# A change to a kernel

A Trainium2 kernel in raw Bass. Each change is traced through the code before it is run; then its result is given, and at the end why.

## The inputs

From the reference program:

~~~python
kernel_name = 'mk_gnn_preln_d2_gnn_r64_813fa7'
~~~

The reference program's inputs, by name, type and shape:

~~~text
x: float32 [100000, 128]
src: int32 [50000]
dst: int32 [50000]
edge_attr_16: float32 [50000, 16]
L0_gnn_Ws: float32 [3, 128, 128]
L0_gnn_att_src: float32 [3, 128]
L0_gnn_att_dst: float32 [3, 128]
L0_gnn_bias: float32 [3, 128]
L1_gnn_enc_w0: float32 [16, 128]
L1_gnn_enc_b0: float32 [128]
L1_gnn_w1_0: float32 [128, 256]
L1_gnn_b1_0: float32 [256]
L1_gnn_g0: float32 [256]
L1_gnn_be0: float32 [256]
L1_gnn_rm0: float32 [256]
L1_gnn_rv0: float32 [256]
L1_gnn_w2_0: float32 [256, 128]
L1_gnn_b2_0: float32 [128]
L1_gnn_enc_w: float32 [2, 16, 128]
L1_gnn_enc_b: float32 [2, 128]
L1_gnn_w1: float32 [2, 256, 256]
L1_gnn_b1: float32 [2, 256]
L1_gnn_g: float32 [2, 256]
L1_gnn_be: float32 [2, 256]
L1_gnn_rm: float32 [2, 256]
L1_gnn_rv: float32 [2, 256]
L1_gnn_w2: float32 [2, 256, 128]
L1_gnn_b2: float32 [2, 128]
~~~

## The kernel

This version passes the check below. Parts that the changes do not touch are left out, as marked.

~~~python
from contextlib import ExitStack
import concourse.bass as bass
from concourse import mybir
ALU = mybir.AluOpType
ACT = mybir.ActivationFunctionType
F32 = mybir.dt.float32
I32 = mybir.dt.int32
BF16 = mybir.dt.bfloat16
P = 128
J = 4
TN = P * J
U = 8
# ... lines 13 to 18 left out
C = 128
H = 256
DE = 16
EA = DE + 1
# ... lines 23 to 26 left out
def gnn_program(nc, x, src, dst, attr, Ws, a_src, a_dst, gat_b, enc_w0, enc_b0, w1_0, b1_0, g_0, be_0, rm_0,
# ... lines 28 to 33 left out
    R = -(-E // (P * U))
    R += 1 - R % 2
    ET = R * U
# ... lines 37 to 39 left out
    EB = ET // NB_
# ... lines 41 to 60 left out
    ind_d = dram("ind_d", (R, U, U * P))
# ... lines 62 to 64 left out
    with ExitStack() as ctx:
        def sb(name, shape, dt=F32):
            return ctx.enter_context(nc.sbuf_tensor(name, shape, dt))
        def sem(name):
            return ctx.enter_context(nc.semaphore(name))
        def sems(name, n):
            return [sem(f"{name}{k}") for k in range(n)]
        ps = [ctx.enter_context(nc.psum_tensor(f"ps{k}", [P, 512], F32)) for k in range(8)]
# ... lines 73 to 81 left out
        W = sb("W", [P, M, C])
# ... lines 83 to 85 left out
        ENC = sb("ENC", [EA, M, C])
        ENCT = sb("ENCT", [P, M, EA])
# ... lines 88 to 95 left out
        GB = sb("GB", [P, M, C])
        AR = sb("AR", [P, 2, M, C])
        VC = sb("VC", [P, 2 * M])
        VR = sb("VR", [P, 2 * M, C])
        rowI = sb("rowI", [EB, 3, NB_, P], I32)
        keys = sb("keys", [P, 6, ET])
# ... lines 102 to 111 left out
        s_w = sem("s_w")
        s_idx = sem("s_idx")
        s_pool = sem("s_pool")
        s_rowf, s_keys, s_enct, s_vc, s_setup, s_pe, s_dclr = [
            sem(n) for n in ["s_rowf", "s_keys", "s_enct", "s_vc", "s_setup", "s_pe", "s_dclr"]]
        s_v = sem("s_v")
        s_gate = sem("s_gate")
        s_need = sem("s_need")
        n_idx = [0]
        weight_loads = [
            (W[:, :, :], Ws.rearrange("m k c -> k m c")),
# ... lines 123 to 135 left out
        for m in range(M):
            weight_loads += [(GB[:, m, :], gat_b[m:m + 1, :].to_broadcast([P, C])),
# ... lines 138 to 145 left out
        aH = sb("aH", [P, 2, J, C])
        aT = sb("aT", [P, 2, 4, TN])
        aS = sb("aS", [P, 2, TN])
        aO = sb("aO", [P, 2, 2, J, C])
        aYG = sb("aYG", [P, 4, J, 2 * C])
# ... lines 151 to 156 left out
        a_mv, a_rs, a_nm, a_h, a_tp, a_tc, a_mm, a_sg, a_xT, a_bk, a_o, a_y, a_g, a_pv, a_bs = [
            sem(n) for n in ["a_mv", "a_rs", "a_nm", "a_h", "a_tp", "a_tc", "a_mm", "a_sg", "a_xT", "a_bk", "a_o",
# ... lines 159 to 173 left out
        bXs = sb("bXs", [P, 2, U, C])
        bXd_flat = sb("bXd", [P, 4 * U * C])
        bXd = bXd_flat[:, 0:4 * U * C].rearrange("p (s u c) -> p s u c", s=2, u=U)
        pXd = bXd_flat[:, 0:4 * U * C].rearrange("p (s u c) -> p s u c", s=4, u=U)
        bNE = sb("bNE", [P, U, P])
# ... lines 179 to 184 stand in the diff
        bOs = [bO, aT[:, 0, :, :].rearrange("p m n -> p (m n)")[:, 0:2 * U * C].rearrange("p (u c) -> p u c", u=U)]
        bGI = sb("bGI", [P, 2, 2, U], I32)
        bOI = sb("bOI", [P, 2, U], I32)
        bDT = sb("bDT", [P, 3, U])
# ... lines 189 to 194 left out
        bNR = sb("bNR", [P, U])
        bNG = sb("bNG", [P, U])
        RS = [(R + 1) // 2, R // 2]
        not_first, open_first, not_last_r, open_last_r = [aT[0:EB, 1, k, :] for k in range(4)]
# ... lines 199 to 215 stand in the diff
        ZV, ZP, ZA = 15, 12, 2
        l_in = sems("l_in", 2)
        l_ix = sems("l_ix", 2)
        l_xr = sems("l_xr", 2)
        l_st = sems("l_st", 2)
        (p_fe, p_fl, p_kt, p_A, p_dg, p_ag, p_ev, p_c, p_cw, p_ce, p_rw, p_z, p_sg, p_o, p_oi, p_dt, p_dc,
         p_y, p_bs, p_bs2, p_mv, p_ve, p_rs, p_nr, p_nn) = [sem(n) for n in [
             "p_fe", "p_fl", "p_kt", "p_A", "p_dg", "p_ag", "p_ev", "p_c", "p_cw", "p_ce", "p_rw", "p_z", "p_sg", "p_o",
             "p_oi", "p_dt", "p_dc", "p_y", "p_bs", "p_bs2", "p_mv", "p_ve", "p_rs", "p_nr", "p_nn"]]
        s_zero = sem("s_zero")
        s_eps = sem("s_eps")
        d_ix = sem("d_ix")
        d_c = sem("d_c")
        e_a = sem("e_a")
        dG = bO
        dS = bNE
# ... lines 232 to 237 left out
        d_at, d_k, d_gi, d_oi, d_t, d_s, d_acc, d_o = [
            sem(n) for n in ["d_at", "d_k", "d_gi", "d_oi", "d_t", "d_s", "d_acc", "d_o"]]
        fX = bXs
        fGI = sb("fGI", [P, 2, U], I32)
        fOI = sb("fOI", [P, 2, U], I32)
        f_gi = sem("f_gi")
        f_oi = sem("f_oi")
# ... lines 245 to 247 left out
        def message_rows(r):
            return msg_d[bass.ds(r * P, P), :].rearrange("p (u c) -> p u c", u=U)
# ... lines 250 to 254 left out
        eS = aO[:, 0, :, :, :]
# ... lines 256 to 259 left out
        eET = sb("eET", [KA, 2, TN], BF16)
        eZ = aT[:, 0, :, :].rearrange("p (k h) n -> p k h n", k=2)
        eO = aH
# ... lines 263 to 267 left out
        e_q = sem("e_q")
        e_s, e_tp, e_tc, e_z, e_zr, e_y, e_o, e_v = [
            sem(n) for n in ["e_s", "e_tp", "e_tc", "e_z", "e_zr", "e_y", "e_o", "e_v"]]
# ... lines 271 to 292 left out
        def inside(i):
            return not isinstance(i, int) or 0 <= i < R
        def past(i):
            return not isinstance(i, int) or i >= 0
# ... lines 297 to 299 left out
        def _(sp):
# ... lines 301 to 340 left out
            def h0_out(p):
                for k in range(2):
                    stores_before(a_sh, p, k)
                    sp.wait_ge(a_h, 2 * J * p + J * (k + 1))
                    sp.dma_start(tile_of(2 * p + k)(xh_d[:, C:2 * C]), aH[:, k, :, :]).then_inc(a_sh[k], 16)
# ... lines 346 to 351 left out
            def yg_out(p, q):
                for k in range(2):
                    set_stores_before(a_sy, p, q, k)
                    sp.wait_ge(a_g, 2 * J * p + J * (k + 1))
                    sp.dma_start(tile_of(2 * p + k)(yg_d), aYG[:, 2 * q + k, :, :]).then_inc(a_sy[2 * q + k], 16)
            def a_pair(p, q, n, first, last):
# ... lines 358 to 367 left out
                for m, (o, s) in enumerate(((x1_d, a_s1), (x2_d, a_s2))):
                    for k in range(2):
                        stores_before(s, p, k)
                        sp.wait_ge(a_o, 4 * p + 2 * m + k + 1)
                        sp.dma_start(tile_of(2 * p + k)(o), aO[:, k, m, :, :]).then_inc(s[k], 16)
# ... lines 373 to 385 left out
            with sp.Fori(0, R) as i:
                sp.dma_start(ind_d[bass.ds(i, 1), :, :].rearrange("o u (g n) -> (o u g) n", g=2),
                             zeros[0:2 * U, 0:U * P // 2]).then_inc(q_ind, 16)
            sp.wait_ge(k_v, 6)
            sp.wait_ge(q_ind, 16 * R)
            with nc.allow_non_contiguous_dma(reason="rows of every second partition"):
                for u in range(U):
                    sp.dma_start(ind_d[:, u, u * P:(u + 1) * P],
                                 slF[u // NB_:EB:U // NB_, (u % NB_) * P:(u % NB_ + 1) * P]).then_inc(q_ind, 16)
            def zero_tile(m, b, t):
                sp.dma_start(agg_d[m][b][bass.ds(t * TN, TN), :].rearrange("(p j) c -> p (j c)", j=J),
                             zeros[:, 0:J * AW[m]]).then_inc(s_zero, 16)
            def by_round(buf, i):
                return buf[bass.ds(i * P, P), :].rearrange("p (u c) -> p u c", u=U)
            each = (NT + 1) // R
            for m in range(M):
                def p1_round(i, s, n, m=m):
                    sp.wait_ge(q_g[s], 16 * U * row_sets(m, s, n))
                    sp.sem_inc(s_gate, 1)
                    sp.dma_start(by_round(xs_d, i), bXs[:, s, :, :]).then_inc(q_sp[s], 16)
# ... lines 406 to 414 left out
                def load_rows_of(i, rr, m=m):
                    s = rr % 2
                    sp.dma_start(bXs[:, s, :, :], by_round(xs_d, i)).then_inc(l_in[s], 16)
                    own = [xhc_d, x1c_d, x2c_d][m]
                    rows = by_round(own, i)[:, :, C:2 * C] if m == 0 else by_round(own, i)
                    sp.dma_start(pXd[:, rr, :, :], rows).then_inc(l_in[s], 16)
                def p2_round(i, rr, h, m=m):
                    s, r = rr % 2, m * R + i
                    if inside(i + 1):
                        if past(i - 1):
                            sp.wait_ge(p_ag, 2 * r)
                        if past(i - 3):
                            sp.wait_ge(p_o, 2 * (r - 2))
                        sp.sem_inc(s_gate, 1)
                        load_rows_of(i + 1, (rr + 1) % 4)
                    if inside(i):
# ... lines 431 to 437 stand in the diff
                                sp.wait_ge(p_y, i - 1)
                                sp.sem_inc(s_gate, 1)
                            sp.dma_start(pXR[:, s, :, :], by_round(xhc_d, i)[:, :, 0:C]).then_inc(l_xr[s], 16)
                    if inside(i - 1) and m < M - 1:
# ... lines 442 to 444 left out
                sp.wait_ge(q_d, (m + 1) * R)
                for s in range(2):
                    sp.wait_ge(q_sp[s], 16 * row_sets(m, s, RS[s] - 1))
                    if m:
# ... lines 449 to 454 stand in the diff
                for u in range(U):
                    left = E - (t0 + u) * P
                    if left > 0:
                        k = min(P, left)
# ... lines 459 to 461 left out
            def attr_round(r):
                sp.dma_start(dG[:, :, C:C + DE],
                             attr[bass.ds(r * (U * P), U * P), :].rearrange("(u p) c -> p u c", p=P)
# ... lines 465 to 473 left out
            for m in range(M):
# ... lines 475 to 482 left out
                def load_ea(k, t):
                    sp.dma_start(eET[:, k, :], eaT_d[bass.ds(t, 1), :, :].rearrange("o r n -> (o r) n")
# ... lines 485 to 487 left out
                def e_out(p, more, m=m, n0=n0, into=into):
                    for k in range(2):
                        if isinstance(p, int) and 2 * p + k >= N // TN:
# ... lines 491 to 496 left out
                def e_pair(p, first, more, m=m, n0=n0):
# ... lines 498 to 501 left out
                    if m == 0:
                        for k in range(2):
                            sp.wait_ge(e_tc, 4 * p + 2 * (k + 1))
                            sp.dma_start(eaT_d[bass.ds(2 * p + k, 1), :, :].rearrange("o r n -> (o r) n"),
# ... lines 506 to 512 left out
                if m:
                    def message_load(i, s, n, m=m):
                        sp.wait_ge(f_st[s], 16 * ((m - 1) * RS[s] + n + 1))
# ... lines 516 to 542 left out
        def _(pool):
# ... lines 544 to 546 left out
            pool.memset(last_row[:, :], 0.0)
            pool.memset(flip[:, :], 0.0)
            pool.memset(later[:, :], 1.0)
            pool.memset(ones_row[:, :], 1.0)
            pool.memset(zeros[:, :], 0.0)
# ... lines 552 to 557 stand in the diff
                pool.sem_inc(s, 16)
            pool.wait_ge(s_pool, 1)
            pool.memset(rowS[0:1, 1, 0:1], -2)
            pool.memset(self_ea[:, :, 0:1], 1.0)
            pool.memset(self_ea[:, :, DE:EA], 1.0)
# ... lines 563 to 595 left out
                a_rstd(4 * (NA - 1) + 2 + k + 1, k, 2)
            n_last = pool.to_reg(N - 1)
            lim2 = pool.to_reg(2 * N - 1)
            for s in a_sh + a_s1 + a_s2:
# ... lines 600 to 605 stand in the diff
                        pool.wait_ge(q_d, m * R + i - 1)
                        pool.wait_ge(q_sp[s], 16 * row_sets(m, s, n - 1))
                    pool.wait_ge(q_gi, m * R + i + 1)
                    pool.sem_inc(s_gate, 1)
                    for u in range(U):
                        pool.indirect_dma_start(bXs[:, s, u, :], None, gat_src[m],
                                                bass.IndirectOffsetOnAxis(ap=bGI[:, s, 1 if m == 0 else 0, u:u + 1], axis=0),
                                                bounds_check=lim2 if m == 0 else n_last, oob_is_err=False
                                                ).then_inc(q_g[s], 16)
                        if m == 0:
                            pool.indirect_dma_start(bXd[:, s, u, :], None, xh_d,
                                                    bass.IndirectOffsetOnAxis(ap=bGI[:, s, 0, u:u + 1], axis=0),
                                                    bounds_check=n_last, oob_is_err=False).then_inc(q_g[s], 16)
                if m:
                    pool.wait_ge(p_ag, 2 * m * R)
                b_rounds(pool, p1_gather)
                def p2_scatter(i, s, m=m):
                    wid = 2 * C if m == M - 1 else C
                    pool.wait_ge(p_oi, m * R + i + 1)
                    for u in range(U):
# ... lines 626 to 630 left out
                        pool.indirect_dma_start(gat_out[m], bass.IndirectOffsetOnAxis(ap=bOI[:, s, u:u + 1], axis=0),
                                                bOs[s][:, u, 0:wid], None, bounds_check=n_last,
                                                oob_is_err=False).then_inc(b_sc[s], 16)
                def p2_round(i, rr, h, m=m):
                    s = rr % 2
                    if m < M - 1:
                        if inside(i - 1):
                            p2_scatter(i - 1, 1 - s)
                        return
                    if inside(i - 1):
# ... lines 641 to 646 left out
                        pool.tensor_tensor(bNR[:, :], bRS[:, 1, :], bNG[:, :], ALU.mult).then_inc(p_nr, 1)
                    if inside(i - 2):
                        p2_scatter(i - 2, s)
                p_rounds(pool, p2_round)
                for s in range(2):
                    pool.wait_ge(b_sc[s], 16 * U * (m + 1) * RS[s])
# ... lines 653 to 655 left out
            def add_rows(m, u, index):
                pool.indirect_dma_start(agg_d[m][u % 2], bass.IndirectOffsetOnAxis(ap=index, axis=0),
# ... lines 658 to 688 left out
            for m in range(1, M):
# ... lines 690 to 694 left out
                def messages_in(i, s, n, m=m, f0=f0):
# ... lines 696 to 698 left out
                    pool.tensor_copy(fGI[:, s, :], IDX[:, 1, bass.ds(i * U, U)]).then_inc(f_gi, 1)
# ... lines 700 to 712 left out
                def f_add(i, s, n, m=m):
# ... lines 714 to 718 left out
                    pool.tensor_copy(fOI[:, s, :], IDX[:, 6, bass.ds(i * U, U)]).then_inc(f_oi, 1)
# ... lines 720 to 727 left out
        def _(act):
# ... lines 729 to 732 left out
            def normed(p, q, c):
                for k in range(2):
                    act.wait_ge(a_nm, c + k + 1)
                    act.wait_ge(a_sh[k], 16 * (p + 1))
                    for j in range(J):
                        act.activation(aH[:, k, j, :], aX[:, 2 * q + k, j, :], ACT.Relu, bias=aNM[:, k, 0, j:j + 1],
                                       scale=aRS[:, k, 0, j:j + 1]).then_inc(a_h, 1)
            def by_channel(p):
                for k in range(2):
                    act.wait_ge(a_tp, 2 * p + k + 1)
                    act.copy(aT[:, k, 0, :], ps[k][:, :]).then_inc(a_tc, 1)
            def normed_y(q, c, k):
                act.wait_ge(a_nm, c + k + 1)
                yg = aYG[:, 2 * q + k, :, :]
# ... lines 747 to 749 left out
            def a_pair(p, q, n, first, last):
                c = 2 if first else 4 * p
                for m in range(M):
                    for k in range(2):
# ... lines 754 to 756 left out
                        if m:
                            act.wait_ge(a_bk, 2 * M * p + 2 * (m - 1) + k + 1)
                            act.wait_ge([a_s1, a_s2][m - 1][k], 16 * (p + 1))
                            act.copy(aO[:, k, m - 1, :, :], ps[4 + k][:, :].rearrange("p (j c) -> p j c", j=J)
# ... lines 761 to 771 left out
            for m in range(M):
# ... lines 773 to 776 left out
                def diagonals(i, s, m=m):
                    act.wait_ge(p_fe, m * R + i + 1)
                    for u in range(U):
                        act.activation(bSW[:, u, :], ident[:, :], ACT.Copy, scale=pFE[:, s, 2, u:u + 1]).then_inc(p_dg, 1)
                def p2_round(i, rr, h, m=m):
# ... lines 782 to 803 stand in the diff
                def d_round(r, m=m):
                    for u in range(U):
                        act.wait_ge(d_acc, U * r + u + 1)
                        if not isinstance(r, int) or r > 0:
                            act.wait_ge(d_a[u % 2], 16 * ((U // 2) * (r - 1) + u // 2 + 1))
                        act.copy(dO[:, u, 0:AW[m]], ps[2 + u % 4][:, 0:AW[m]]).then_inc(d_o, 1)
# ... lines 810 to 814 left out
                def turned(p, m=m, n0=n0):
                    for k in range(2):
                        act.wait_ge(e_tp, n0 + 2 * p + k + 1)
                        if m == 0:
                            act.wait_ge(e_se[k], 16 * (p + 1))
                            act.copy(eET[:, k, :], ps[6 + k][0:KA, :]).then_inc(e_tc, 1)
                        act.copy(eHT[:, k, :], ps[k][:, :]).then_inc(e_tc, 1)
# ... lines 822 to 838 left out
        def _(pe):
            def cols(b, u):
                return ps[b][:, u * P:(u + 1) * P]
            pe.wait_ge(s_pool, 2)
            pe.wait_ge(s_rowf, 1)
            for k in range(3):
                for b in range(NB_):
                    mm = pe.transpose(ps[k][:, b * EB:(b + 1) * EB], rowF[:, k, b, :], ident[0:EB, 0:EB])
                mm.then_inc(s_pe, 1)
            pe.wait_ge(s_keys, 1)
            pe.matmul(ps[3][:, 0:ET], last_row[:, :], keys[:, 1, :], start=True, stop=True).then_inc(s_pe, 1)
            pe.wait_ge(s_w, 16 * NW)
            for m in range(M):
                mm = pe.transpose(ps[4][:, m * EA:(m + 1) * EA], ENC[:, m, :], ident[0:EA, 0:EA])
            mm.then_inc(s_pe, 1)
            pe.wait_ge(s_enct, 1)
            for m in range(M):
                mm = pe.matmul(ps[5 + m][0:EA, 0:H], ENCT[:, m, :], W1B[:, m, :], start=True, stop=True)
            mm.then_inc(s_pe, 1)
            pe.wait_ge(s_vc, 1)
            for q in range(2 * M):
                mm = pe.transpose(ps[q // 4][:, (q % 4) * P:(q % 4 + 1) * P], VC[:, q:q + 1].to_broadcast([P, P]),
                                  ident[:, :])
            mm.then_inc(s_pe, 1)
            pe.wait_ge(s_setup, 1)
            def a_turn(p):
                for k in range(2):
                    pe.wait_ge(a_h, J * (2 * p + k + 1))
                    for j in range(J):
                        mm = pe.transpose(ps[k][:, j * P:(j + 1) * P], aH[:, k, j, :], ident[:, :])
                    mm.then_inc(a_tp, 1)
            def a_mul(p, m, k):
# ... lines 871 to 874 left out
                pe.matmul(ps[2 + k][:, :], W[:, m, :], aT[:, k, m, :], start=True, stop=True).then_inc(a_mm, 1)
            def a_back(p, m, k):
# ... lines 877 to 879 left out
                for j in range(J):
                    mm = pe.transpose(ps[4 + k][:, j * P:(j + 1) * P], aT[:, k, m + 1, j * P:(j + 1) * P], ident[:, :])
                mm.then_inc(a_bk, 1)
# ... lines 883 to 894 left out
            def to_slab(bank, cl, order, blocks):
                for b in range(NB_):
                    to = ps[bank][0:EB, blocks[b] * P:(blocks[b] + 1) * P]
                    if order is ident:
                        mm = pe.transpose(to, by_block(cl)[:, b, :], ident[:, :])
                    else:
                        mm = pe.matmul(to, by_block(cl)[:, b, :], order[:, :], start=True, stop=True)
                return mm
            def from_slab(bank, sl, blocks):
                for b in range(NB_):
                    mm = pe.transpose(ps[bank][:, b * EB:(b + 1) * EB], sl[:, blocks[b] * P:(blocks[b] + 1) * P],
# ... lines 906 to 917 left out
            pe.wait_ge(k_v, 1)
            to_slab(0, is_last[:, :], flip, DOWN).then_inc(k_p, 1)
            pe.wait_ge(k_v, 3)
            end_row(open_first[:, SLF - 1:SLF]).then_inc(k_p, 1)
            pe.wait_ge(k_v, 4)
            end_row_back(open_last_r[:, SLF - 1:SLF]).then_inc(k_p, 1)
            pe.wait_ge(k_v, 5)
            end_row_back(shut_last_r[:, SLF - 1:SLF]).then_inc(k_p, 1)
            for m in range(M):
# ... lines 927 to 970 left out
                def keys_along(i, s, m=m):
                    pe.wait_ge(p_fe, m * R + i + 1)
                    for u in range(U):
                        mm = pe.transpose(cols(u // 4, u % 4), pFE[:, s, 0, u:u + 1].to_broadcast([P, P]), ident[:, :])
                        if u % 4 == 3:
                            mm.then_inc(p_kt, 1)
                def p2_round(i, rr, h, m=m):
                    s, r = rr % 2, m * R + i
# ... lines 979 to 1006 stand in the diff
                    pe.wait_ge(d_k, r + 1)
                    for u in range(U):
                        pe.transpose(cols(u // 4, u % 4), dK[:, u:u + 1].to_broadcast([P, P]), ident[:, :]
                                     ).then_inc(d_t, 1)
# ... lines 1011 to 1021 left out
                def f_round(i, s, n, m=m):
                    r = m * R + i
                    keys_out(r)
                    pe.wait_ge(f_ld[s], 16 * ((m - 1) * RS[s] + n + 1))
# ... lines 1026 to 1039 left out
                def turn(p, m=m, n0=n0):
                    for k in range(2):
# ... lines 1042 to 1045 left out
                        for j in range(J):
                            mm = pe.transpose(ps[k][:, j * P:(j + 1) * P], eS[:, k, j, :], ident[:, :])
                        mm.then_inc(e_tp, 1)
                def e_pair(p, more, m=m, n0=n0, tc=tc, tc0=tc0):
# ... lines 1050 to 1060 left out
                    for k in range(2):
# ... lines 1062 to 1066 left out
                        for j in range(J):
                            for h in range(2):
                                mm = pe.matmul(ps[6 + k][:, j * P:(j + 1) * P], eZ[:, k, h, j * P:(j + 1) * P],
                                               W2[:, m, h, :], start=(h == 0), stop=(h == 1))
                        mm.then_inc(e_y, 1)
# ... lines 1072 to 1077 left out
        def _(v):
            done = [0]
            def link(ins):
                done[0] += 1
                ins.then_inc(s_v, 1)
# ... lines 1083 to 1086 left out
            for k in range(3):
                ins = v.tensor_copy(keys[:, k, :], ps[k][:, 0:ET])
            ins.then_inc(s_keys, 1)
# ... lines 1090 to 1119 left out
            for m in range(M):
                for w in range(2):
                    ins = v.tensor_tensor_reduce(bTL[:, 2 * m + w, 0:C], W[:, m, :], AR[:, w, m, :], 1.0, 0.0, ALU.mult, ALU.add,
                                                 VC[:, 2 * m + w:2 * m + w + 1])
            ins.then_inc(s_vc, 1)
# ... lines 1125 to 1141 left out
            def stats(buf, k, w, slot):
                for j in range(J):
                    ins = v.bn_stats(aBS[:, k, w, j, :], buf[:, slot, j, 0:C])
                return ins
            def aggr(k, w):
                for j in range(J):
                    ins = v.bn_aggr(aMV[:, k, w, j, :], aBS[:, k, w, j, :])
                ins.then_inc(a_mv, 1)
            def shift(k, w, n):
                v.wait_ge(a_rs, n)
                v.scalar_tensor_tensor(out=aNM[:, k, w, :], in0=aMV[:, k, w, :, 0], scalar=-1.0, in1=aRS[:, k, w, :],
                                       op0=ALU.mult, op1=ALU.mult).then_inc(a_nm, 1)
            def a_stats(buf, w, q, c, loads=None):
                for k in range(2):
                    if loads is not None:
                        v.wait_ge(a_x[2 * q + k], 16 * (loads + 1))
                    ins = stats(buf, k, w, 2 * q + k)
                ins.then_inc(a_bs, 1)
# ... lines 1160 to 1202 left out
            def steps(s, base, per):
                n = [0]
                def step(ins, wait=True):
                    n[0] += 1
                    ins.then_inc(s, 1)
# ... lines 1208 to 1211 left out
            def scan(out, keep, add, first, op0, op1):
                return v.tensor_tensor_scan(out=out, data0=keep, data1=add, initial=first, op0=op0, op1=op1)
# ... lines 1214 to 1219 left out
            v.sem_inc(k_v, 1)
# ... lines 1221 to 1223 left out
            v.sem_inc(k_v, 1)
            link(scan(open_first, not_first, not_first, 1.0, ALU.min, ALU.min))
            v.sem_inc(k_v, 1)
            v.wait_ge(k_p, 1)
            v.tensor_scalar(not_last_r, ps[0][0:EB, :], -1.0, 1.0, ALU.mult, ALU.add)
            link(v.tensor_scalar(cut_last_r, ps[0][0:EB, :], -BIG, None, ALU.mult))
            v.wait_ge(k_p, 2)
            v.tensor_copy(ENDS[:, 0, :], ps[7][0:1, 0:EB])
            link(scan(open_last_r, not_last_r, not_last_r, 1.0, ALU.min, ALU.min))
            v.sem_inc(k_v, 1)
            link(scan(shut_last_r, cut_last_r, cut_last_r, 0.0, ALU.min, ALU.min))
            v.wait_ge(k_p, 3)
            link(v.tensor_copy(ENDS[:, 1, :], ps[7][0:1, 0:EB]))
            v.sem_inc(k_v, 1)
            for b in range(NB_):
                ins = v.tensor_scalar(slF[:, b * P:(b + 1) * P], slT[:, b * P:(b + 1) * P], slU[:, b * P:b * P + 1], None,
                                      ALU.is_equal)
            link(ins)
            v.sem_inc(k_v, 1)
            v.wait_ge(k_p, 4)
            link(v.tensor_copy(ENDS[:, 2, :], ps[7][0:1, 0:EB]))
            for m in range(M):
# ... lines 1246 to 1249 left out
                def indices(i, s, m=m, pick=pick):
                    v.tensor_copy(bGI[:, s, :, :], IDX[:, pick:pick + 2, bass.ds(i * U, U)]).then_inc(q_gi, 1)
                def p1_round(i, s, n, m=m, vs=vs, vd=vd, indices=indices, heads=heads):
# ... lines 1253 to 1255 left out
                    for u in range(U):
                        ins = v.tensor_tensor_reduce(bTL[:, u, :], bXs[:, s, u, :], vs, 1.0, 0.0, ALU.mult, ALU.add,
                                                     bDT[:, 0, u:u + 1])
                        if m == 0:
                            v.tensor_tensor_reduce(bNE[:, u, :], bXd[:, s, u, C:2 * C], vd, 1.0, 0.0, ALU.mult, ALU.add,
                                                   bDT[:, 1, u:u + 1])
                            ins = v.tensor_tensor_reduce(bSW[:, u, :], bXd[:, s, u, C:2 * C], vs, 1.0, 0.0, ALU.mult,
                                                         ALU.add, bDT[:, 2, u:u + 1])
                    ins.then_inc(q_dt, 1)
# ... lines 1265 to 1267 left out
                    v.tensor_copy(SC[:, 0:heads, bass.ds(i * U, U)], bDT[:, 0:heads, :]).then_inc(q_d, 1)
# ... lines 1269 to 1315 left out
                link(scan(slT, cut_last_r, ps[0][0:EB, :], -BIG, ALU.add, ALU.max))
                v.sem_inc(z_v, 1)
                v.wait_ge(z_p, z0 + 2)
                link(scan(CARRY[:, 1:EB + 1], ENDS[:, 2, :], ps[7][0:1, 0:EB], -BIG, ALU.add, ALU.max))
# ... lines 1320 to 1333 left out
                link(v.scalar_tensor_tensor(out=slV, in0=not_first, scalar=0.0, in1=ps[0][0:EB, :], op0=ALU.is_equal,
                                            op1=ALU.mult))
                link(scan(slT, not_first, slV, 0.0, ALU.mult, ALU.add))
                v.sem_inc(z_v, 1)
                v.wait_ge(z_p, z0 + 7)
                link(scan(CARRY[:, 1:EB + 1], ENDS[:, 0, :], ps[7][0:1, 0:EB], 0.0, ALU.mult, ALU.add))
# ... lines 1340 to 1342 left out
                link(v.scalar_tensor_tensor(out=slU, in0=open_first, scalar=COL[0:EB, 0:1], in1=slT, op0=ALU.mult,
# ... lines 1344 to 1349 left out
                link(scan(slT, not_first, slW, 0.0, ALU.mult, ALU.add))
                v.sem_inc(z_v, 1)
                v.wait_ge(z_p, z0 + 9)
                link(scan(CARRY[:, 1:EB + 1], ENDS[:, 0, :], ps[7][0:1, 0:EB], 0.0, ALU.mult, ALU.add))
# ... lines 1354 to 1356 left out
                link(v.scalar_tensor_tensor(out=slU, in0=open_first, scalar=COL[0:EB, 0:1], in1=slT, op0=ALU.mult,
# ... lines 1358 to 1362 left out
                v.wait_ge(z_p, z0 + 11)
                in_column_order(keys[:, 2, :], 4)
                link(in_column_order(keys[:, 3, :], 5))
                v.wait_ge(z_p, z0 + 12)
# ... lines 1367 to 1401 stand in the diff
                            v.wait_ge(p_dc, r - 2)
                        for u in range(U):
                            v.tensor_tensor_reduce(bTL[:, u, :], bOs[s][:, u, 0:C], next_d, 1.0, 0.0, ALU.mult, ALU.add,
                                                   bDT[:, 0, u:u + 1])
                            ins = v.tensor_tensor_reduce(dO[:, u, 0:C], bOs[s][:, u, 0:C], next_s, 1.0, 0.0, ALU.mult, ALU.add,
                                                         bDT[:, 1, u:u + 1])
# ... lines 1408 to 1413 stand in the diff
                            if m < M - 1:
                                v.wait_ge(l_st[1 - s], 16 * (m * RS[1 - s] + h + (s - 1) // 2))
                            v.sem_inc(s_gate, 1)
                        v.tensor_copy(bOI[:, 1 - s, :], IDX[:, 4, bass.ds((i - 1) * U, U)]).then_inc(p_oi, 1)
                        for g in range(2):
                            v.wait_ge(p_sg, 2 * (r - 1) + g + 1)
                            v.tensor_tensor(bOs[1 - s][:, 4 * g:4 * g + 4, 0:C], bTH[:, 4 * g:4 * g + 4, :],
                                            pXd[:, (rr - 1) % 4, 4 * g:4 * g + 4, :], ALU.add).then_inc(p_o, 1)
                        if m == M - 1:
# ... lines 1423 to 1427 left out
                            for u in range(U):
                                ins = v.bn_stats(bBS[:, u, :], bOs[1 - s][:, u, 0:C])
                            ins.then_inc(p_bs, 1)
                            v.wait_ge(p_bs, i)
                            v.sem_inc(s_gate, 1)
                            for u in range(U):
                                ins = v.bn_aggr(bMV[:, u, :], bBS[:, u, :])
# ... lines 1435 to 1441 stand in the diff
            for s in range(2):
                v.wait_ge(b_sc[s], 16 * U * M * RS[s])
            v.wait_ge(p_nn, U * R)
            v.memset(dG[:, :, C + DE:C + EA], 1.0)
            link(v.memset(dG[:, :, C:C + DE], 0.0))
            v.sem_inc(s_dclr, 1)
            for m in range(M):
                if m == 0:
                    v.tensor_copy(dGI[:, :], IDX[:, 3, 0:U]).then_inc(d_gi, 1)
                def d_round(i, m=m):
                    r = m * R + i
                    v.tensor_copy(dK[:, :], keys[:, 0, bass.ds(i * U, U)]).then_inc(d_k, 1)
                    v.wait_ge(d_k, r + 1)
                    for u in range(U):
                        if u % 4 == 0:
                            v.wait_ge(d_t, U * r + u + 4)
                        v.tensor_scalar(dS[:, u, :], ps[u // 4][:, (u % 4) * P:(u % 4 + 1) * P], dK[:, u:u + 1], None,
                                        ALU.is_equal).then_inc(d_s, 1)
                    if m == 0:
                        step = steps(d_c, i * 4, 4)
                        for u in range(U):
                            ins = v.scalar_tensor_tensor(out=bTL[:, u, 0:C], in0=ps[u // 4][:, (u % 4) * P:(u % 4 + 1) * P],
                                                         scalar=dK[:, u:u + 1], in1=later[:, :], op0=ALU.is_equal,
                                                         op1=ALU.mult, accum_out=bNM[:, u:u + 1])
                        step(ins)
                        step(v.tensor_scalar(bPR[:, :], bNM[:, :], 0.0, None, ALU.is_equal))
                        step(v.scalar_tensor_tensor(out=bMX[:, :], in0=dK[:, :], scalar=0.0, in1=bPR[:, :],
                                                    op0=ALU.is_ge, op1=ALU.mult))
                        v.scalar_tensor_tensor(out=bPR[:, :], in0=dK[:, :], scalar=trash_id[:, 0:1],
                                               in1=bMX[:, :], op0=ALU.subtract, op1=ALU.mult).then_inc(d_c, 1)
                        v.wait_ge(d_c, 4 * i + 4)
                        v.tensor_scalar(IDX[:, 6, bass.ds(i * U, U)], bPR[:, :], trash_id[:, 0:1], None, ALU.add
# ... lines 1474 to 1476 left out
                    if m == 0:
# ... lines 1478 to 1480 left out
                        v.tensor_copy(dGI[:, :], IDX[:, 3, bass.ds(i * U + U, U)]).then_inc(d_gi, 1)
# ... lines 1482 to 1485 left out
                        v.tensor_copy(dOI[:, :], IDX[:, 6, bass.ds(i * U, U)]).then_inc(d_oi, 1)
# ... lines 1487 to 1491 left out
                def add_up(p, m=m, n0=n0):
# ... lines 1493 to 1496 left out
                    if m == 0:
# ... lines 1498 to 1505 left out
                        for k in range(2):
                            ins = v.tensor_tensor(eQ[:, 0, k * J:(k + 1) * J, :], eA[:, k, 0, :, C:C + EA],
# ... lines 1508 to 1558 left out
~~~

## The check

Each version is built for the chip and then run in the instruction-level simulator with its race detector on. The run must end, and the outputs must be finite and agree with the reference within bounds. A version can fail by a data race, a semaphore race, a deadlock, NaN or inf, wrong values, a read of memory that it has not written, or a refusal by the build. The simulator fills memory that was never written with NaN and refuses most reads of bytes that still belong to an earlier tile.

## Change 1, to the kernel above

~~~diff
--- before.py
+++ after.py
@@ -179,6 +179,8 @@
         bSW = sb("bSW", [P, U, P])
         bTL = sb("bTL", [P, U, C])
         bA = sb("bA", [P, U * P])
+        pA = [bNE, aH[:, :, :, :].rearrange("p k j c -> p (k j) c")]
+        pAT = [bA, aYG[:, 0, :, :].rearrange("p j c -> p (j c)")]
         bTH = sb("bTH", [P, U, C])
         bO = sb("bO", [P, U, 2 * C])
         rowF = bO[0:EB, :, :].rearrange("p u c -> p (u c)")[:, 0:3 * NB_ * P].rearrange("p (k b c) -> p k b c", k=3, b=NB_)
@@ -199,17 +201,17 @@
         cut_last_r, shut_last_r = [aS[0:EB, k, :] for k in range(2)]
         slab = aYG[0:EB, :, :, :].rearrange("p k j c -> p (k j c)").rearrange("p (k n) -> p k n", k=8)
         slT, slU, slE, slS, slW, slV, slR, slF = [slab[:, k, :] for k in range(8)]
-        pIN = aO[0:U, :, :, :, :].rearrange("p k m j c -> p (k m j c)").rearrange("p (s n) -> p s n", s=2)
+        pIN = aO[:, :, :, :, :].rearrange("p k m j c -> p (k m j c)").rearrange("p (s n) -> p s n", s=2)
         pXR = aX[:, :, :, :].rearrange("p k j c -> p (k j c)").rearrange("p (s u c) -> p s u c", s=2, u=U)
         pFE = sb("pFE", [P, 2, 3, U])
-        pFL = sb("pFL", [P, 2, U])
+        pFL = sb("pFL", [P, 2, 2, U])
         pC = sb("pC", [P, 2, U + 1])
-        pCW = sb("pCW", [U, C])
+        pCW = sb("pCW", [P, C])
         b_sc = [sem(f"b_sc{s}") for s in range(2)]
         q_g = sems("q_g", 2)
         q_sp = sems("q_sp", 2)
         q_gi, q_dt, q_d, q_ind = [sem(n) for n in ["q_gi", "q_dt", "q_d", "q_ind"]]
-        k_v, k_p = sem("k_v"), sem("k_p")
+        k_v, k_p, k_z = sem("k_v"), sem("k_p"), sem("k_z")
         y_v, y_p = sem("y_v"), sem("y_p")
         z_v, z_p, z_a = sem("z_v"), sem("z_p"), sem("z_a")
         YV, YP = 6, 6
@@ -431,7 +433,7 @@
                         if past(i - 2):
                             sp.wait_ge(p_rw, 2 * (r - 1))
                         sp.sem_inc(s_gate, 1)
-                        sp.dma_start(pIN[:, s, :], ind_d[bass.ds(i, 1), :, :].rearrange("o u n -> (o u) n")
+                        sp.dma_start(pIN[0:U, s, :], ind_d[bass.ds(i, 1), :, :].rearrange("o u n -> (o u) n")
                                      ).then_inc(l_ix[s], 16)
                         if m == M - 1:
                             if past(i - 2):
@@ -449,6 +451,7 @@
                         sp.wait_ge(l_st[s], 16 * m * RS[s])
                 if m == 0:
                     sp.wait_ge(q_ind, 16 * (R + U))
+                    sp.wait_ge(k_z, 1)
                 load_rows_of(0, 0)
                 p_rounds(sp, p2_round)
             def attrs(r, t0):
@@ -552,6 +555,7 @@
             pool.memset(mhalf[:, :], -0.5)
             pool.memset(self_ea[:, :, :], 0.0)
             pool.memset(pC[:, :, :], 0.0)
+            pool.memset(pCW[:, :], 0.0)
             pool.memset(CARRY[:, :], 0.0)
             pool.memset(IDX[:, :, :], 0).then_inc(s_pool, 1)
             for s in a_sh + a_s1 + a_s2 + a_xc + a_sy + e_se + e_st:
@@ -600,6 +604,7 @@
                 pool.wait_ge(s, 16 * (NA + 1))
             for s in a_xc + a_sy:
                 pool.wait_ge(s, 16 * (NA // 2 + 1))
+            pool.memset(pIN[:, :, :], 0.0).then_inc(k_z, 1)
             for m in range(M):
                 def p1_gather(i, s, n, m=m):
                     if not isinstance(i, int) or i > 1:
@@ -782,22 +787,22 @@
                     s, r = rr % 2, m * R + i
                     if inside(i - 1):
                         act.wait_ge(p_cw, r)
-                        act.copy(pCW[:, :], ps[6][0:U, 0:C]).then_inc(p_ce, 1)
+                        act.copy(pCW[0:U, :], ps[6][0:U, 0:C]).then_inc(p_ce, 1)
                     if inside(i - 2) and m == M - 1:
                         act.wait_ge(p_nr, i - 1)
                         for u in range(U):
                             act.activation(bOs[s][:, u, C:2 * C], bOs[s][:, u, 0:C], ACT.Relu, bias=bNR[:, u:u + 1],
                                            scale=bRS[:, 1, u:u + 1]).then_inc(p_nn, 1)
+                    if inside(i):
+                        for g in range(2):
+                            act.wait_ge(p_ag, 2 * r + g + 1)
+                            act.copy(pAT[s][:, g * TN:(g + 1) * TN], ps[2 + g][:, :]).then_inc(p_ev, 1)
+                    if inside(i + 1):
+                        diagonals(i + 1, 1 - s)
                     if inside(i - 1):
                         for g in range(2):
                             act.wait_ge(p_z, 2 * (r - 1) + g + 1)
                             act.activation(bTH[:, 4 * g:4 * g + 4, :], bTH[:, 4 * g:4 * g + 4, :], ACT.Sigmoid).then_inc(p_sg, 1)
-                    if inside(i):
-                        for g in range(2):
-                            act.wait_ge(p_ag, 2 * r + g + 1)
-                            act.copy(bA[:, g * TN:(g + 1) * TN], ps[2 + g][:, :]).then_inc(p_ev, 1)
-                    if inside(i + 1):
-                        diagonals(i + 1, 1 - s)
                 diagonals(0, 0)
                 p_rounds(act, p2_round)
             for m in range(M):
@@ -979,28 +984,33 @@
                     if inside(i - 1):
                         pe.wait_ge(p_c, r)
                         pe.matmul(ps[6][0:U, 0:C], pC[:, 1 - s, 0:U], W[:, m, :], start=True, stop=True).then_inc(p_cw, 1)
+                    if inside(i):
+                        pe.wait_ge(l_in[s], 32 * (m * RS[s] + h + 1))
+                        for u in range(U):
+                            pe.wait_ge(p_A, U * r + u + 1)
+                            pe.wait_ge(p_dg, U * r + u + 1)
+                            pe.matmul(cols(2 + u // 4, u % 4), bXs[:, s, u, :], pA[s][:, u, :], start=True, stop=False)
+                            mm = pe.matmul(cols(2 + u // 4, u % 4), pXd[:, rr, u, :], bSW[:, u, :], start=False, stop=True)
+                            if u % 4 == 3:
+                                mm.then_inc(p_ag, 1)
+                    if inside(i - 1):
                         pe.wait_ge(p_ce, r)
                         pe.wait_ge(l_ix[1 - s], 16 * (m * RS[1 - s] + h + (rr % 2 - 1) // 2 + 1))
                         if past(i - 2):
                             pe.wait_ge(p_z, 2 * (r - 1))
                         for u in range(U):
-                            pe.matmul(cols(4 + u // 4, u % 4), bA[:, u * P:(u + 1) * P], W[:, m, :], start=True, stop=False)
+                            pe.matmul(cols(4 + u // 4, u % 4), pAT[1 - s][:, u * P:(u + 1) * P], W[:, m, :], start=True,
+                                      stop=False)
                             mm = pe.matmul(cols(4 + u // 4, u % 4), pIN[:, 1 - s, u * P:(u + 1) * P], pCW[:, :],
                                            start=False, stop=True)
                             if u % 4 == 3:
                                 mm.then_inc(p_rw, 1)
-                    if inside(i):
-                        pe.wait_ge(l_in[s], 32 * (m * RS[s] + h + 1))
-                        for u in range(U):
-                            pe.wait_ge(p_A, U * r + u + 1)
-                            pe.wait_ge(p_dg, U * r + u + 1)
-                            pe.matmul(cols(2 + u // 4, u % 4), bXs[:, s, u, :], bNE[:, u, :], start=True, stop=False)
-                            mm = pe.matmul(cols(2 + u // 4, u % 4), pXd[:, rr, u, :], bSW[:, u, :], start=False, stop=True)
-                            if u % 4 == 3:
-                                mm.then_inc(p_ag, 1)
-                    if inside(i + 1):
-                        keys_along(i + 1, 1 - s)
+                    if inside(i + 2):
+                        pe.wait_ge(p_A, U * (r + 2))
+                        keys_along(i + 2, s)
                 keys_along(0, 0)
+                pe.wait_ge(p_A, U * (m * R + 1))
+                keys_along(1, 1)
                 p_rounds(pe, p2_round)
             for m in range(M):
                 def keys_out(r):
@@ -1367,35 +1377,22 @@
                 link(in_column_order(keys[:, 5, :], 6))
                 def early_fields(i, s):
                     v.tensor_copy(pFE[:, s, :, :], keys[:, 1:4, bass.ds(i * U, U)]).then_inc(p_fe, 1)
+                def masks(i, s, m=m):
+                    r = m * R + i
+                    v.wait_ge(p_fe, r + 1)
+                    for u in range(U):
+                        if u % 4 == 0:
+                            v.wait_ge(p_kt, 2 * r + u // 4 + 1)
+                        v.tensor_scalar(pA[s][:, u, :], ps[u // 4][:, (u % 4) * P:(u % 4 + 1) * P], pFE[:, s, 0, u:u + 1],
+                                        pFE[:, s, 1, u:u + 1], ALU.is_equal, ALU.mult).then_inc(p_A, 1)
                 def p2_round(i, rr, h, m=m, next_s=next_s, next_d=next_d):
                     s, r = rr % 2, m * R + i
-                    if inside(i - 1):
-                        v.wait_ge(p_ev, 2 * r)
-                        v.tensor_copy(pFL[:, :, :], keys[:, 4:6, bass.ds((i - 1) * U, U)]).then_inc(p_fl, 1)
+                    if inside(i + 2):
+                        v.wait_ge(p_dg, U * (r + 1))
+                        v.wait_ge(p_A, U * (r + 1))
+                        early_fields(i + 2, s)
                     if inside(i + 1):
-                        early_fields(i + 1, 1 - s)
-                    if inside(i - 1):
-                        v.wait_ge(p_fl, r)
-                        if m or past(i - 2):
-                            v.wait_ge(p_c, r - 1)
-                        v.tensor_copy(pC[:, 1 - s, 0:1], pC[:, s, U:U + 1])
-                        scan(pC[:, 1 - s, 1:U + 1], pFL[:, 0, :], bA[:, P - 1:U * P:P], pC[:, s, U:U + 1], ALU.mult,
-                             ALU.add).then_inc(p_c, 1)
-                    if inside(i):
-                        v.wait_ge(p_fe, r + 1)
-                        for u in range(U):
-                            if u % 4 == 0:
-                                v.wait_ge(p_kt, 2 * r + u // 4 + 1)
-                            v.tensor_scalar(bNE[:, u, :], ps[u // 4][:, (u % 4) * P:(u % 4 + 1) * P], pFE[:, s, 0, u:u + 1],
-                                            pFE[:, s, 1, u:u + 1], ALU.is_equal, ALU.mult).then_inc(p_A, 1)
-                    if inside(i - 1):
-                        for u in range(U):
-                            if u % 4 == 0:
-                                v.wait_ge(p_rw, 2 * (r - 1) + u // 4 + 1)
-                            ins = v.scalar_tensor_tensor(out=bTH[:, u, :], in0=ps[4 + u // 4][:, (u % 4) * P:(u % 4 + 1) * P],
-                                                         scalar=pFL[:, 1, u:u + 1], in1=GB[:, m, :], op0=ALU.mult, op1=ALU.add)
-                            if u % 4 == 3:
-                                ins.then_inc(p_z, 1)
+                        masks(i + 1, 1 - s)
                     if inside(i - 2) and m < M - 1:
                         v.wait_ge(p_o, 2 * (r - 1))
                         if m or past(i - 3):
@@ -1408,6 +1405,26 @@
                         ins.then_inc(p_dt, 1)
                         v.wait_ge(p_dt, r - 1)
                         v.tensor_copy(SC[:, 1:3, bass.ds((i - 2) * U, U)], bDT[:, 0:2, :]).then_inc(p_dc, 1)
+                    if inside(i):
+                        if past(i - 2):
+                            v.wait_ge(p_z, 2 * (r - 1))
+                        v.tensor_copy(pFL[:, s, :, :], keys[:, 4:6, bass.ds(i * U, U)]).then_inc(p_fl, 1)
+                        v.wait_ge(p_ev, 2 * (r + 1))
+                        v.wait_ge(p_fl, r + 1)
+                        if m or past(i - 1):
+                            v.wait_ge(p_c, r)
+                        v.tensor_copy(pC[:, s, 0:1], pC[:, 1 - s, U:U + 1])
+                        scan(pC[:, s, 1:U + 1], pFL[:, s, 0, :], pAT[s][:, P - 1:U * P:P], pC[:, 1 - s, U:U + 1], ALU.mult,
+                             ALU.add).then_inc(p_c, 1)
+                    if inside(i - 1):
+                        for u in range(U):
+                            if u % 4 == 0:
+                                v.wait_ge(p_rw, 2 * (r - 1) + u // 4 + 1)
+                            ins = v.scalar_tensor_tensor(out=bTH[:, u, :], in0=ps[4 + u // 4][:, (u % 4) * P:(u % 4 + 1) * P],
+                                                         scalar=pFL[:, 1 - s, 1, u:u + 1], in1=GB[:, m, :], op0=ALU.mult,
+                                                         op1=ALU.add)
+                            if u % 4 == 3:
+                                ins.then_inc(p_z, 1)
                     if inside(i - 1):
                         if m or past(i - 3):
                             v.wait_ge(b_sc[1 - s], 16 * U * (m * RS[1 - s] + h + (s - 1) // 2))
@@ -1435,7 +1452,9 @@
                             ins.then_inc(p_bs2, 1)
                             v.wait_ge(p_bs2, i)
                             v.tensor_scalar(bNG[:, :], bMV[:, :, 0], -1.0, None, ALU.mult).then_inc(p_mv, 1)
-                early_fields(0, 0)
+                for k in range(2):
+                    early_fields(k, k)
+                masks(0, 0)
                 p_rounds(v, p2_round)
                 if m < M - 1:
                     v.wait_ge(p_dc, (m + 1) * R)
~~~

### Trace

1. The diff, in order.
 - `pA` = bNE plus a view of aH; `pAT` = bA plus a view of aYG[:,0]. Masks and evacuated aggregates become two-slot.
 - `pIN` and `pCW` grow to 128 partitions; `pFL` gets two slots; semaphore `k_z` is new.
 - SP loads only `pIN[0:U]` and waits `k_z` once. Pool zeroes pCW at setup and pIN after phase A.
 - Act: evacuation and `diagonals(i+1)` now come before the sigmoids.
 - PE: `ag(i)` (ps[2], ps[3]) moves before `rw(i-1)` (ps[4], ps[5]); `keys_along` runs two rounds ahead (ps[0], ps[1]).
 - Vector: `early_fields(i+2)`, `masks(i+1)`, the i-2 block, the scan of round i, then z of i-1.

2. Shapes. aH is [P,2,4,128], so "p (k j) c" gives [P,8,128], matching bNE. aYG[:,0] is [P,4,256], flat 1024 = U*P, matching bA. pIN is 2048 elements split into 2 x 1024. The row matmul takes lhsT [128,128] and rhs pCW [128,128], so both operands contract over 128. pFL grows by 64 bytes per partition; pCW reserves nothing new, since fewer partitions still cost the same bytes.

3. Does K=128 read unwritten rows? `pool.memset(pIN[:, :, :], 0.0).then_inc(k_z, 1)` covers rows 8..127, and SP's `sp.wait_ge(k_z, 1)` precedes every ind load. PE waits l_ix, so memset, k_z, DMA, l_ix, PE is a chain. pCW rows 8..127 come from the setup memset, issued before the IDX memset that raises s_pool; each Pool core works in order on its own partitions. PE waits `s_pool` at 2, and act writes rows 0..7 only after p_cw. Later loads touch only 0..7, so the zeros last for all m.

4. Does the pIN memset strike a live aO? aO's stores use a_s1 and a_s2, and the loop `for s in a_sh + a_s1 + a_s2` waits for them just above the memset. Act's writes of aO precede those stores through a_o. Whether an omitted line puts another name on aO in this phase is not printed.

5. aH as mask slot 1. Vector's first write is masks(1), in round 0. aH's stores a_sh are waited by Pool ahead of its gathers; those raise q_g, which leads into p1 and on to Vector. PE's transposes of aH precede the k_p values that Vector waits for. Ordered.

6. aYG[:,0] is exactly slab rows 0 and 1, slT and slU. Could act overwrite a live slab? Act writes `pAT[1]` in round 1 after p_ag, which needs p_A, which Vector raises only after its z section, including `v.wait_ge(z_p, z0 + 12)`. In the next m Vector writes slT again after p_rw of all rounds, so PE's reads of pAT[1] are over. slF is slab row 7, in aYG[:,3], outside the view. a_sy stores are also waited by Pool before the gathers.

7. Prologue by hand, m=0. Vector: p_fe=1, p_fe=2, then masks(0) waits p_kt. PE: keys_along(0) waits p_fe 1 and raises p_kt to 2; masks(0) raises p_A to 8; PE waits p_A 8, then keys_along(1) waits p_fe 2, already issued. Act: diagonals(0) raises p_dg to 8. No cycle.

8. Round 0. Vector waits p_dg 8 and p_A 8, refills pFE[0] for round 2, runs masks(1) after p_kt 3 and 4, then copies pFL[0] and waits p_ev 2. PE runs ag(0) on p_A and p_dg up to 8, then waits p_A 16 and p_fe 3 for keys_along(2): both come before Vector's p_ev wait. Act evacuates (p_ev 2), then diagonals(1) on p_fe 2. Vector scans, p_c=1.

9. Middle round i, r=i. PE: cw waits p_c i (scan of i-1, previous Vector trip); ag(i); then p_ce from act's first item; rw(i-1) after p_z 2(i-1). Act evacuates i before waiting p_z of i-1, and Vector's z of i-1 comes after p_ev of i. So the order ag, evacuate, scan, z, sigmoid, p_o agrees on all three engines. The old act order would have stalled here; the swapped blocks remove that.

10. Overwrite hazards.
 - ps[2], ps[3]: ag(i) follows `pe.wait_ge(p_c, r)`, and scan(i-1) waited p_ev 2i.
 - ps[0], ps[1]: keys_along(i+2) waits p_A 8(i+2), all masks of i+1 read.
 - pA[1-s]: masks(i+1) replaces round i-1, whose p_ag is behind the p_ev wait of the previous Vector trip.
 - pAT[s]: act writes round i after p_ag(i). PE issued rw(i-2) in trip i-1, and the Trainium skill states that matmuls complete in program order. The scan reader of i-2 is behind p_c.
 - pFE[s]: the two waits p_dg and p_A cover act and Vector; PE's read is behind p_kt, which masks(i) awaited.
 - pFL[s]: `v.wait_ge(p_z, 2 * (r - 1))` covers z of i-2.
 - bSW: diagonals(i+1) follow both p_ag waits of round i.

11. pC. Round i writes slot s; PE read slot s (round i-2) in trip i-1, before ag(i), which p_ev implies. The carry reads pC[1-s,U] after p_c r. At a new m, i=0 reads slot 1 as the former code did: there round 0 was handled at s=1, writing pC[0] and reading pC[1,U]. Same values.

12. The moved i-2 block waits p_o 2(r-1), raised by Vector in trip i-1, and reads bOs[s] from there. Its scratch dO is defined in omitted lines; an alias with aH or aYG cannot be excluded from the page.

13. Tail. Trip R-2: i+2=R fails `inside`, so no fields or keys; masks(R-1) still run on keys from trip R-3. Trip R-1: ag, evacuation, scan. Trip R: cw, rw, z, sigmoid, output. Counts end at p_A = 8R, p_kt = 2R, p_fe = R on every side, so the next m's offsets agree. At m+1, pFE[0] and pA[0] are free, since p_ev for R-1 was awaited. One open point: in a rolled loop `inside(i + 2)` is always true, so p_rounds must leave the last two rounds unrolled; its bounds are not printed.

14. Weighing. Each printed hazard has a closing wait, and the reordering is consistent over PE, act and Vector. The riskiest new access is act's write into aYG[:,0] over the slabs, closed by the z_p 12 wait ahead of p_A and p_ag. What remains is unseen: the loop bounds and omitted aliases. A pass is forecast.

Verdict before the run: it passes the check (chance of passing: 77 in 100).

### Result

The version passed the check. It also gave the right result on a Trainium2 chip.

## Why change 1 passed

A near version failed with a data race:

~~~text
RaceCondition: Single-core race (core 0)
WRITE(pFE) without proper synchronization with prior op READ(pFE) which is DVE instruction #6861, but this WRITE is only synchronized with DVE instructions through #6859.
Prior Instruction I-11726 : DVE TensorScalarPtr wait:S[p_kt]>=1 out=[dt.float32@bNE_set:[[1024, 128], [1, 128]]] in=[dt.float32@ps0_set:[[512, 128], [1, 128]], dt.float32@pFE_set:[[48, 128], [1, 1]], dt.float32@pFE_set+8:[[48, 128], [1, 1]]] op0=AluOpType.is_equal reverse0=False op1=AluOpType.mult reverse1=False apply_transpose=False is_tensor_scalar_addr=False is_scalar_tensor_tensor=False is_tensor_tensor_scan=False negate_second_output=False  update:S[p_A]++1
[cut]
~~~

From that version to this one:

~~~diff
--- before.py
+++ after.py
@@ -1390,4 +1390,5 @@
                     if inside(i + 2):
                         v.wait_ge(p_dg, U * (r + 1))
+                        v.wait_ge(p_A, U * (r + 1))
                         early_fields(i + 2, s)
                     if inside(i + 1):
@@ -1406,4 +1407,6 @@
                         v.tensor_copy(SC[:, 1:3, bass.ds((i - 2) * U, U)], bDT[:, 0:2, :]).then_inc(p_dc, 1)
                     if inside(i):
+                        if past(i - 2):
+                            v.wait_ge(p_z, 2 * (r - 1))
                         v.tensor_copy(pFL[:, s, :, :], keys[:, 4:6, bass.ds(i * U, U)]).then_inc(p_fl, 1)
                         v.wait_ge(p_ev, 2 * (r + 1))
~~~

The easiest place to break is the refill of `pFE`. It has two slots, and fields now run two rounds ahead, so `early_fields(i + 2, s)` overwrites the slot that round i used. Three engines read that slot: PE in `keys_along(i)`, Act in `diagonals(i)` and Vector in `masks(i)`. PE's reads end before `p_kt`, which `masks(i)` awaits; `v.wait_ge(p_dg, U * (r + 1))` covers Act; `v.wait_ge(p_A, U * (r + 1))` covers Vector itself.

The near version lacks the last line; it also lacks the `p_z` wait ahead of the `pFL` refill, which this message does not concern. Its message names a Vector read with `p_kt` >= 1, scalars at `pFE` and `pFE+8`, and output `bNE`: the first mask of round 0, in slot 0. The write the message does not print is likely `early_fields(2, 0)`. Its `p_dg` wait reaches back through Act only to the early Vector copy, so it is ordered through #6859, while the read is #6861.

The deciding rule comes from the message: a Vector write after a Vector read of the same bytes needs a wait or an explicit drain that covers the read; queue order alone did not satisfy the checker. Here `p_A` at 8 for round 0 covers all eight masks. The near version on a chip: not run.

The trace in hindsight. Step 10 decided it: its `pFE[s]` line names both waits and says `p_dg` covers Act and `p_A` covers Vector, and the near version's message bears out the Vector half. Step 8 has the right numbers, 8 and 8, for the refill in round 0.

Steps 4, 12 and 13 left doubts on omitted lines: other names on `aO`, the storage of `dO`, and the bounds of `p_rounds`. The passing run shows no fault from them in the simulated case, and the chip run gave the right result. Step 14 ranked the write into `aYG` as riskiest; its ordering holds, but the near failure was at `pFE`.

To carry over. When a two-slot buffer is refilled a round earlier, list every engine that reads the old slot, the refilling engine included, and check that a wait covers each one's last read; a wait on one reader's semaphore need not cover another's.
